# A change to a kernel

A Trainium2 kernel in raw Bass. Each change is traced through the code before it is run; then its result is given, and at the end why.

## The inputs

From the reference program:

~~~python
kernel_name = 'mk_seq_preln_d1_jaxref_r8_7f64cf'
_drawn_inputs = setup_inputs
def setup_inputs(seed: int=0):
    np.random.seed(seed)
    _w = jnp.asarray
    def _L0_attn_setup():
        import jax, jax.numpy as jnp
        import numpy as np
        B, S, D, H = (2, 256, 256, 16)
        HD = D // H
        def _alibi_slopes(num_heads):
            ratio = 2.0 ** (-8.0 / num_heads)
            return ratio ** jnp.arange(1, num_heads + 1, dtype=jnp.float32)
        key = jax.random.key(seed)
        ks = jax.random.split(key, 9)
        sd = 1.0 / np.sqrt(D)
        inp = {'x': jax.random.normal(ks[0], (B, S, D), dtype=jnp.float32)}
        for i, name in enumerate(['Wq', 'Wk', 'Wv', 'Wo']):
            inp[name] = jax.random.normal(ks[1 + i], (D, D), dtype=jnp.float32) * sd
        for i, name in enumerate(['bq', 'bk', 'bv', 'bo']):
            inp[name] = jax.random.normal(ks[5 + i], (D,), dtype=jnp.float32) * 0.02
        return inp
    _L0_attn_in = _L0_attn_setup()
    def _L0_ffn_setup():
        import jax, jax.numpy as jnp
        import numpy as np
        EPS = 1e-08
        def _quantize(w):
            gamma = jnp.mean(jnp.abs(w))
            return jnp.clip(jnp.round(w / (gamma + EPS)), -1.0, 1.0)
        def _bitlinear(x, w):
            return jnp.matmul(x, _quantize(w).T)
        key = jax.random.key(seed)
        k1, k2, k3, k4 = jax.random.split(key, 4)
        d, h = (256, 704)
        x = jax.random.normal(k1, (4, 256, d), dtype=jnp.float32)
        w1 = jax.random.normal(k2, (h, d), dtype=jnp.float32)
        w2 = jax.random.normal(k3, (h, d), dtype=jnp.float32)
        w3 = jax.random.normal(k4, (d, h), dtype=jnp.float32)
        return {'x': x, 'w1': w1, 'w2': w2, 'w3': w3}
    _L0_ffn_in = _L0_ffn_setup()
    _d = {'L0_attn_x': _L0_attn_in['x'], 'L0_attn_Wq': _L0_attn_in['Wq'], 'L0_attn_bq': _L0_attn_in['bq'], 'L0_attn_Wk': _L0_attn_in['Wk'], 'L0_attn_bk': _L0_attn_in['bk'], 'L0_attn_Wv': _L0_attn_in['Wv'], 'L0_attn_bv': _L0_attn_in['bv'], 'L0_attn_Wo': _L0_attn_in['Wo'], 'L0_attn_bo': _L0_attn_in['bo'], 'L0_ffn_w1': _L0_ffn_in['w1'], 'L0_ffn_w2': _L0_ffn_in['w2'], 'L0_ffn_w3': _L0_ffn_in['w3']}
    _x0 = _d['L0_attn_x']
    _d['L0_attn_x'] = jax.random.normal(jax.random.fold_in(jax.random.key(seed), 1), (1, 2048, 256), dtype=_x0.dtype)
    del _x0
    return _d
def setup_inputs(seed=0):
    import zlib
    import numpy as np
    out = dict(_drawn_inputs(seed))
    spreads = {}
    factors = {'L0_attn_bq': 6.572, 'L0_attn_bk': 8.0}
    for name, (base, spread) in spreads.items():
        noise = np.random.default_rng([zlib.crc32(name.encode()), seed]).standard_normal(out[name].shape)
        drawn = base * np.exp(spread * noise) if base else spread * noise
        out[name] = jnp.asarray(drawn.astype(out[name].dtype))
    for name, factor in factors.items():
        out[name] = (out[name] * factor).astype(out[name].dtype)
    return out
~~~

## The kernel

This version passes the check below. Parts that the changes do not touch are left out, as marked.

~~~python
import concourse.bass as bass
from concourse import mybir
from contextlib import ExitStack
def preln_layer(nc, x, Wq, bq, Wk, bk, Wv, bv, Wo, bo, w1, w2, w3, alibi, out):
    F32, F32R, BF16 = mybir.dt.float32, mybir.dt.float32r, mybir.dt.bfloat16
    ALU = mybir.AluOpType
    ACT = mybir.ActivationFunctionType
    AX = mybir.AxisListType
    _, T, D = x.shape
    FH = w1.shape[0]
    H = 16
    HD = D // H
    P = 128
    CH = 512
    NCH = T // CH
    TPC = CH // P
    G = 4
    NHG = H // G
    KT = D // P
    GM = NHG // KT
    FT = (FH + P - 1) // P
    FROWS = [min(P, FH - i * P) for i in range(FT)]
    HALF = CH // 2
    EPS = 1e-5
    QEPS = 1e-8
# ... lines 26 to 32 left out
    KSLOTS, QSLOTS, PSLOTS, KPOOL = 7, 3, 11, 5
    SBANKS, RING, SIDE_AFTER = 3, 4, 1
# ... lines 35 to 37 left out
    n_steps = [TPC * (c + 1) for c, _ in units]
    first_step = [sum(n_steps[:u]) for u in range(NU + 1)]
    NS = first_step[NU]
    phase0 = [first_step[c * NHG] for c in range(NCH)] + [NS]
    steps = [(u, j) for u in range(NU) for j in range(n_steps[u])]
# ... lines 43 to 50 left out
    def swap_step(u):
        v = u - 1
        return first_step[u] - (3 if n_steps[v] > TPC else 2)
# ... lines 54 to 58 left out
    def pre_groups(c):
        return ([("xT", c, k) for k in range(KT)] + [(w, c, m) for m in range(KT) for w in "kq"]
                + [("v", c, i) for i in range(TPC // 2)])
    weight_groups = [("w", i, k) for i in range(3) for k in range(2)]
    def post_groups(c):
        up = [[("up", c, h, m) for m in range(FT)] for h in range(2)]
# ... lines 65 to 85 stand in the diff
    def turn_weight(u, k):
        i, h, t = turn_of(u, k)
        return 0.16 + 0.44 * (1 if i < units[u][0] else (t + 1) / TPC)
    def vector_room(s):
        c, ph = units[steps[s][0]][0], s - phase0[units[steps[s][0]][0]]
        cost = SIDE_COST.get(side[s] and side[s][0], (0, 0))
# ... lines 92 to 94 left out
        if s in TERN_STEPS:
            room -= 1.5
        if c >= 1 and ph == POST_AT[c] + 3 or ph in (LN_AT[c], LN_AT[c] + 2):
            room -= 1.3
        if c >= 1 and ph == 5:
# ... lines 100 to 102 left out
    step_swap = [None] * NS
    for u in range(1, NU):
# ... lines 105 to 107 left out
        s, done = a, 0.0
        for k in range(n_turns(u)):
            while (done + weight[k] / 2) / sum(weight) > sum(room[:s - a + 1]) / sum(room):
                s += 1
# ... lines 112 to 124 stand in the diff
    order = head_groups + [g for g in side if g] + tail_groups
    number = {g: i for i, g in enumerate(order)}
    READS_LAST = {"gamma": "v", "ctxT": "v", "ctxB": "a", "xT": "a", "k": "a", "q": "a", "v": "v", "w": "a", "wo": "v",
                  "x2T": "v", "up": "v", "down": "v"}
    def reads_last(g):
        return "v" if g in head_splits else READS_LAST[g[0]]
    NHEAD, NTAIL0 = len(head_groups), len(order) - len(tail_groups)
# ... lines 132 to 138 stand in the diff
        e = reads_last(g)
        emptied.append((e, 1 + sum(reads_last(q) == e for q in order[:i])))
    def ring_groups(groups):
        return [("side", *g) for g in groups if in_s_bank[number[g]] == 0]
# ... lines 143 to 156 stand in the diff
    for use in ring_use:
        turns_to.append(turns_to[-1] + (use[0] == "turn"))
        ready_to.append(ready_to[-1] + (use[0] != "side"))
    splits = [g for g in order if g[0] in "kq"]
    split_no = {g: i for i, g in enumerate(splits)}
    halves = [g for g in order if g[0] in ("x2T", "up")]
    half_no = {g: i for i, g in enumerate(halves)}
    ups = [g for g in order if g[0] == "up"]
    up_no = {g: i for i, g in enumerate(ups)}
    parts = nc.dram_tensor("parts", (2, NCH, NHG, HD, 2, G, CH), F32, kind="Internal").ap()
    alibi_parts = nc.dram_tensor("alibi_parts", (2, H, T), F32, kind="Internal").ap()
    rden_dram = nc.dram_tensor("rden_dram", (NCH, H, CH), F32, kind="Internal").ap()
    ctx_dram = nc.dram_tensor("ctx_dram", (NCH, NHG, G, 32, CH), F32, kind="Internal").ap()
    es = ExitStack()
    with es:
# ... lines 172 to 176 left out
        qst = sb("qst", [P, QSLOTS, G, CH], F32R)
        probs = sb("probs", [P, PSLOTS, CH])
        vals = sb("vals", [P, T // P, H, VW])
        xin = sb("xin", [P, TPC, D])
        xnT = sb("xnT", [P, KT, CH])
        wq_s, wk_s, wv_s, wo_s = (sb(n, [P, KT, D]) for n in ("wq_s", "wk_s", "wv_s", "wo_s"))
        w1T, w2T = sb("w1T", [P, KT, FH], F32R), sb("w2T", [P, KT, FH], F32R)
        w3T = sb("w3T", [P, FT, D], F32R)
# ... lines 185 to 192 left out
        xn2 = work[:, 1024:2048].rearrange("p (t n) -> p t n", t=TPC)
        x1 = work[:, 2048:3072].rearrange("p (t n) -> p t n", t=TPC)
# ... lines 195 to 211 left out
        x2T = sb("x2T", [P, 2, KT, HALF], F32R)
# ... lines 213 to 222 left out
        st = sb("st", [P, TPC, 6])
        mv = sb("mv", [P, TPC, 2])
# ... lines 225 to 227 left out
        rstd = sb("rstd", [P, TPC])
# ... lines 229 to 243 left out
        def hT_of(g):
            return hT_last if g[1:3] == (NCH - 1, 1) else hT[:, :, :, :]
# ... lines 246 to 250 left out
        x_in = sem("x_in")
# ... lines 252 to 272 left out
        rstd_ok = sem("rstd_ok")
        xn0_ok = sem("xn0_ok")
        xn_ok = sem("xn_ok")
        xn2_ok = sem("xn2_ok")
# ... lines 277 to 279 left out
        side_ready = sem("side_ready")
# ... lines 281 to 287 left out
        q_in = [sem(f"q_in{i}") for i in range(QSLOTS)]
# ... lines 289 to 306 left out
        lo_ok = sem("lo_ok")
# ... lines 308 to 313 left out
        def need_ring_bank(eng, x):
# ... lines 315 to 317 left out
            elif i >= 0 and ring_use[i][0] == "swap":
                eng.wait_ge(mT_ok, ring_use[i][1] + 1)
# ... lines 320 to 332 left out
        def need_side(eng, g):
            eng.wait_ge(side_ready, number[g] + 1)
        def need_empty(eng, g):
            e, n = emptied[number[g]]
            eng.wait_ge(side_a if e == "a" else side_v, n)
        @block.sync
        def _(sp):
            def load_x(c):
                if c >= 1:
                    need_side(sp, ("xT", c - 1, KT - 1))
                sp.dma_start(xin[:, :, :], x[0, c * CH:(c + 1) * CH, :].rearrange("(t p) d -> p t d", p=P))\
                    .then_inc(x_in, 16)
            def load_x1(c):
# ... lines 346 to 351 left out
                sp.dma_start(x1_of(c), x[0, c * CH:(c + 1) * CH, :].rearrange("(t p) d -> p t d", p=P))\
                    .then_inc(x1_in if c < NCH - 1 else xlast_in, 16)
            def store_parts(g):
                i = split_no[g]
                w = 0 if g[0] == "q" else 1
                need_split(sp, g)
                for part in range(2):
                    sp.dma_start(parts[w, g[1], g[2] * GM:(g[2] + 1) * GM, :, part, :, :], hi_lo(i)[:, part, :])\
                        .then_inc(parts_out[i % 2], 16)
# ... lines 361 to 365 left out
            def load_k(n):
                v, i = pieces[n]
                parts_there("k", i, units[v][1])
                if n >= KSLOTS:
                    pu, pi = pieces[n - KSLOTS]
                    sp.wait_ge(scores_ready, G * (first_step[pu] + TPC * pi + TPC))
                if n < KPOOL:
                    sp.wait_ge(k_rows, n + 1)
                elif n < KSLOTS:
                    sp.wait_ge(k_rows_v, n - KPOOL + 1)
                hg = units[v][1]
                src = part_rows(1, i, hg).rearrange("d p h n -> (d p) (h n)")
                for b in range(2):
                    sp.dma_start(kst[b * P // 2:b * P // 2 + R_HALF, n % KSLOTS, :, :].bitcast(F32), src)\
                        .then_inc(k_in[n % KSLOTS], 16)
                alibi_rows(n)
            def load_q(v):
                c, hg = units[v]
                parts_there("q", c, hg)
                if v >= QSLOTS:
                    sp.wait_ge(scores_ready, G * first_step[v - QSLOTS + 1])
                if v < QSLOTS:
                    sp.wait_ge(q_rows, v + 1)
                for a in range(2):
                    src = part_rows(0, c, hg)[:, a:a + 1, :, :].rearrange("d a h n -> d a (h n)")
                    sp.dma_start(qst[a * P // 2:a * P // 2 + R_HALF, v % QSLOTS, :, :].bitcast(F32),
                                 src.to_broadcast([HD, 2, G * CH])).then_inc(q_in[v % QSLOTS], 16)
            def first_half(g, part):
# ... lines 394 to 398 left out
                src = hi_lo(i)[0:G * HD, part, :]
                for b in range(2):
                    row = b * P // 2 + part if g[0] == "k" else part * P // 2 + b
                    end = row // (P // 2) * (P // 2) + R_HALF
                    if g[0] == "k":
                        sp.dma_start(kst[row:end:2, 0, :, :].bitcast(F32), src).then_inc(k_in[0], 16)
                    else:
                        sp.dma_start(qst[row:end:2, 0, :, :].bitcast(F32), src).then_inc(q_in[0], 16)
# ... lines 407 to 423 left out
            def load_ctx(c):
                sp.wait_ge(ctx_out, 16 * (NHG * (c + 1) - (c == NCH - 1)))
# ... lines 426 to 434 left out
            def spread_rden(c):
# ... lines 436 to 442 left out
                for m in range(KT):
                    r, h0 = ctx_rows(c, m), m * P // HD
                    rows = rden_dram[c, h0:h0 + r // HD, :].rearrange("h (a n) -> h a n", a=1)
                    sp.dma_start(den_c[0:r, m, :], rows.to_broadcast([r // HD, HD, CH])).then_inc(ctx_in, 16)
            def store_out(c, h):
                need_empty(sp, ("down", c, h))
                t0 = c * CH + h * HALF
                sp.dma_start(out[0, t0:t0 + HALF, :].rearrange("(t p) d -> p t d", p=P), fin)\
                    .then_inc(out_done, 16)
            def load_raw(i, w):
# ... lines 453 to 455 left out
                sp.dma_start(w_rows[i][0:FH - full, FT - 1, :], w[full:FH, :]).then_inc(raw_in[i], 16)
            load_x(0)
            for dst, src in ((w_raw[0], Wk), (w_raw[1], Wq)):
                sp.dma_start(dst, src.rearrange("(k p) n -> p k n", p=P)).then_inc(wqk_in, 16)
            sp.dma_start(al[:, 0, :], alibi).then_inc(al_in, 16)
            sp.dma_start(wv_s[:, :, :], Wv.rearrange("(k p) n -> p k n", p=P)).then_inc(w_in, 16)
            sp.dma_start(bv_b[:, :], bv.rearrange("(a n) -> a n", a=1).to_broadcast([P, D])).then_inc(w_in, 16)
            sp.wait_ge(pad_ok, 1)
            load_raw(0, w1)
            for dst, src in ((bias_k, bk), (bq_raw, bq)):
                for hg in range(NHG):
                    p0 = hg % GM * G * HD
                    sp.dma_start(dst[p0:p0 + G * HD, hg // GM:hg // GM + 1],
                                 src[hg * G * HD:(hg + 1) * G * HD].rearrange("(h d o) -> d h o", d=HD, o=1),
# ... lines 470 to 472 left out
            for part in range(2):
                sp.dma_start(alibi_parts[part, :, :].rearrange("h (i n) -> (h i) n", n=H * T // P),
                             al[:, 1 + part, :]).then_inc(al_out, 16)
# ... lines 476 to 482 left out
            first_half(("q", 0, 0), 1)
            store_parts(("k", 0, 0))
            store_parts(("q", 0, 0))
            load_k(1)
# ... lines 487 to 501 stand in the diff
            for n in range(3, len(pieces)):
                v, i = pieces[n]
                c = units[v][0]
# ... lines 505 to 511 left out
            for v in range(3, NU):
                c = units[v][0]
                s = max(0, first_step[max(0, v - QSLOTS + 1)] - 1)
# ... lines 515 to 517 left out
            for s, (u, j) in enumerate(steps):
                c, hg = units[u]
                ph = s - phase0[c]
                g = side[s - 1] if s else None
                if g and g[0] in "kq":
                    store_parts(g)
                if g and g[0] == "down":
                    store_out(g[1], g[2])
                for v in q_at.get(s, []):
                    load_q(v)
                for n in k_at.get(s, []):
                    load_k(n)
# ... lines 530 to 549 left out
            sp.wait_ge(out_done, 16 * 2 * NCH)
        @block.gpsimd
        def _(pool):
            chain = [0]
            def link(ins):
                chain[0] += 1
                ins.then_inc(pself, 1)
                pool.wait_ge(pself, chain[0])
# ... lines 558 to 566 left out
            for i in range(2):
                ins = nc.gpsimd.memset(w_rows[i][FROWS[FT - 1]:P, FT - 1, :], 0.0)
            ins.then_inc(pad_ok, 1)
            pool.wait_ge(pad_ok, 1)
            link(nc.gpsimd.memset(ident[:, :], 0.0))
            ins = nc.gpsimd.affine_select(out=ident[:, :], in_=ident[:, :], compare_op=ALU.not_equal, fill=1.0,
                                          base=0, pattern=[[-1, P]], channel_multiplier=1)
            ins.then_inc(ident_ok, 1)
            pool.wait_ge(ident_ok, 1)
            def power(n, t0=0, t1=TPC):
                pool.wait_ge(var_ok, n)
                nc.gpsimd.tensor_tensor(rstd[:, t0:t1], ve[:, t0:t1], mhalf[:, t0:t1], ALU.pow).then_inc(rstd_ok, 1)
                pool.wait_ge(rstd_ok, n)
            def key_rows(n):
                nc.gpsimd.memset(kst[:, n, :, :].bitcast(F32), 1.0).then_inc(k_rows, 1)
                pool.wait_ge(k_rows, n + 1)
            def query_zeros(n):
                link(nc.gpsimd.memset(qst[:, n, :, :].bitcast(F32), 0.0))
            def query_ones(n):
                nc.gpsimd.memset(qst[R_ALIBI:R_ALIBI + 2, n, :, :].bitcast(F32), 1.0).then_inc(q_rows, 1)
                pool.wait_ge(q_rows, n + 1)
# ... lines 588 to 600 left out
            def add_bo(c):
# ... lines 602 to 607 left out
                for t in range(TPC):
                    ins = nc.gpsimd.tensor_tensor(x1_of(c)[:, t, :], x1_of(c)[:, t, :], bo_b[:, :], ALU.add)
                    ins.then_inc(xb_ok, 1)
                    pool.wait_ge(xb_ok, TPC * c + t + 1)
            def split_hidden(g):
                i, m, rows = up_no[g], g[3], FROWS[g[3]]
                need_empty(pool, g)
                if m == 0 and i >= FT:
                    need_side(pool, ("down", ups[i - 1][1], ups[i - 1][2]))
                nc.gpsimd.tensor_copy(hT_of(g)[0:rows, 0, m, :], hid[0:rows, i % 2, :]).then_inc(hi_ok, 1)
                pool.wait_ge(hi_ok, i + 1)
                nc.gpsimd.tensor_tensor(hT_of(g)[0:rows, 1, m, :], hid[0:rows, i % 2, :],
                                        hT_of(g)[0:rows, 0, m, :].bitcast(F32), ALU.subtract).then_inc(lo_ok, 1)
                pool.wait_ge(lo_ok, i + 1)
# ... lines 622 to 628 left out
            def split_lo(g):
                i = split_no[g]
                need_empty(pool, g)
                hi, lo = qk_hl[:, i % 2, 0, :], qk_hl[:, i % 2, 1, :]
                nc.gpsimd.tensor_tensor(lo.bitcast(F32R), qk_f[:, :], hi, ALU.subtract).then_inc(split_ok, 1)
                need_split(pool, g)
            key_rows(1)
            query_zeros(1)
            power(2)
# ... lines 638 to 650 stand in the diff
                ph = s - phase0[c]
                g = side[s]
                if on_diag[s]:
                    for h in range(G):
                        clear_future(s, h)
                    pool.wait_ge(causal_ok, G * diag_before[s + 1])
                if g and g[0] in "kq":
                    split_lo(g)
                if g and g[0] == "up":
                    split_hidden(g)
                if 0 <= s - 2 < KPOOL - QSLOTS:
                    key_rows(QSLOTS + s - 2)
                if c >= 1 and ph == (6 if c < NCH - 1 else 2):
                    add_bo(c - 1)
                if ph == NORM_AT[c]:
                    norm_ctx(c - 1)
                if ph == 2 and c == NCH - 1:
# ... lines 668 to 670 left out
                if (c >= 1 and ph == POST_AT[c] + 2) or ph == LN_AT[c] + 1:
# ... lines 672 to 676 left out
        def _(act):
            def side_op(g):
# ... lines 679 to 698 left out
                elif kind == "w":
# ... lines 700 to 703 left out
                    else:
                        src = wb[:, 0:3 * D].rearrange("p (t n) -> p t n", t=3)
# ... lines 706 to 710 left out
                    for dst, src in outs:
                        ins = nc.scalar.activation(dst, src, ACT.Identity, bias=minus1[0:dst.shape[0], :])
                    ins.then_inc(side_a, 1)
                elif kind == "ctxB":
                    need_side(act, g)
                    act.wait_ge(ctx_ok, KT * NCH)
# ... lines 717 to 724 left out
                elif kind == "up":
                    i, rows = up_no[g], FROWS[g[3]]
# ... lines 727 to 731 left out
            def exps(s, h):
# ... lines 733 to 738 left out
                nc.scalar.activation(probs[:, n % PSLOTS, q0:CH], pS[:, n % SBANKS, q0:CH], ACT.Exp)\
# ... lines 740 to 745 left out
            def size_of_weights(i):
                act.wait_ge(wsum_ok, i + 1)
                act.wait_ge(raw_in[i], 32)
                wr = w_rows[i].rearrange("p t n -> p (t n)")
                nc.scalar.activation(w_abs[:, 0:wr.shape[1]], wr, ACT.Abs, accum_out=wsum[:, i:i + 1])\
                    .then_inc(wsum_ok, 1)
            act.wait_ge(wqk_in, 32)
            for dst, src, scale in ((wk_s, w_raw[0], 1.0), (wq_s, w_raw[1], HD ** -0.5)):
                nc.scalar.activation(dst[:, :, :].rearrange("p k (m d h) -> p (k m) d h", m=NHG, d=HD),
                                     src.rearrange("p k (m h d) -> p (k m) d h", m=NHG, d=HD), ACT.Copy, scale=scale)\
                    .then_inc(w_by_dim, 1)
            for g in head_first[:KT]:
                side_op(g)
            act.wait_ge(bias_in, 16 * 2 * NHG)
            nc.scalar.mul(bias_q[:, :], bq_raw[:, :], HD ** -0.5).then_inc(wsum_ok, 1)
            act.wait_ge(wsum_ok, 1)
# ... lines 762 to 768 stand in the diff
            for s, (u, j) in enumerate(steps):
                for h in range(G):
                    exps(s, h)
                    if h == SIDE_AFTER and side[s]:
# ... lines 773 to 788 stand in the diff
                w = bank(g)
                if kind == "xT":
                    if g[1] >= 1:
                        pe.wait_ge(xn_ok, g[1])
                    for t in range(TPC):
                        if g[1] == 0:
                            pe.wait_ge(xn0_ok, t + 1)
                        ins = pe.transpose(w[:, t * P:(t + 1) * P], xin[:, t, g[2] * P:(g[2] + 1) * P], ident[:, :])
                elif kind in "kq":
# ... lines 798 to 810 stand in the diff
                                            start=k == 0, stop=k == KT - 1)
                elif kind == "gamma":
                    pe.wait_ge(wsum_ok, 4)
                    ins = pe.matmul(w[:, 0:3], ones, wsum[:, 0:3], start=True, stop=True)
                elif kind == "w":
                    wb = w.bitcast(BF16)
                    if g[1] == 0 or g[1] == 1:
                        pe.wait_ge(tern_ok, 3)
                        for t, r in enumerate(FROWS):
                            ins = pe.transpose(wb[:, t * P:t * P + r], tern_v[g[1]][0:r, t, g[2] * P:(g[2] + 1) * P],
                                               identb[0:r, 0:r])
                    else:
                        for i in range(3):
                            f = 3 * g[2] + i
                            r = FROWS[f]
                            for m in range(KT):
                                ins = pe.transpose(wb[0:r, i * D + m * P:i * D + (m + 1) * P],
                                                   tern_v[2][:, m, f * P:f * P + r], identb[:, :])
                elif kind == "ctxT":
                    pe.wait_ge(ctx_saved, NU)
                    for t in range(TPC):
                        ins = pe.transpose(w[:, t * P:(t + 1) * P], ctx_raw[:, t * P:(t + 1) * P], ident[:, :])
                elif kind == "ctxB":
                    need_empty(pe, ("ctxT",))
                    for t in range(TPC):
                        ins = pe.transpose(w[:, t * P:(t + 1) * P], ctx_n[:, t, :], ident[:, :])
                elif kind == "wo":
# ... lines 838 to 840 left out
                    if g[1] == NCH - 1:
                        need_empty(pe, ("ctxB",))
                    for i in range(2):
                        t = 2 * g[2] + i
                        for m in range(KT):
                            ins = pe.matmul(w[:, i * D:(i + 1) * D], ctx_c[:, m, t * P:(t + 1) * P], wo_s[:, m, :],
                                            start=m == 0, stop=m == KT - 1)
                elif kind == "x2T":
                    pe.wait_ge(xn2_ok, g[1] + 1 + (g[2] if g[1] == NCH - 1 else 0))
                    for k in range(KT):
                        for i in range(2):
                            ins = pe.transpose(w[:, k * HALF + i * P:k * HALF + (i + 1) * P],
                                               xn2[:, 2 * g[2] + i, k * P:(k + 1) * P], ident[:, :])
                elif kind == "up":
                    need_empty(pe, ("x2T", g[1], g[2]))
                    m, r = g[3], FROWS[g[3]]
                    for i, wT in enumerate((w1T, w2T)):
                        for k in range(KT):
                            for part in range(2):
                                ins = pe.matmul(w[0:r, i * HALF:(i + 1) * HALF], wT[:, k, m * P:m * P + r],
# ... lines 861 to 875 stand in the diff
                if k == 0:
                    pe.wait_ge(q_in[u % QSLOTS], q_loads(u))
                n = piece0[u] + i
                if h == 0 and t == 0:
# ... lines 880 to 883 left out
                pe.matmul(max_bank(x)[:, 0:N], qst[0:R_MAX, u % QSLOTS, h, t * P:(t + 1) * P],
                          kst[0:R_MAX, n % KSLOTS, h, 0:N], start=True, stop=True).then_inc(max_ready, 1)
            def swap_max(u):
                x = ("swap", u)
                need_ring_bank(pe, x)
                pe.wait_ge(nm_ok, u + 1)
                pe.transpose(max_bank(x)[0:2 * G * TPC, 0:P], nm_hl[:, :, :].rearrange("p a k -> p (a k)"), ident[:, :])\
                    .then_inc(max_ready, 1)
            def scores(s, h):
                u, j = steps[s]
                n = G * s + h
                if n >= SBANKS:
                    pe.wait_ge(probs_ready, n - SBANKS + 1)
# ... lines 897 to 901 left out
                pe.matmul(pS[:, n % SBANKS, q0:CH], kst[0:R_END, sl, h, b:b + P],
                          qst[0:R_END, u % QSLOTS, h, q0:CH], start=True, stop=True).then_inc(scores_ready, 1)
            def weighted(s):
# ... lines 905 to 908 left out
                for h in range(G):
# ... lines 910 to 913 left out
                    pe.matmul(pO[32 * h:32 * h + VW, q0:CH], vals[:, j, units[u][1] * G + h, :],
                              probs[:, (G * s + h) % PSLOTS, q0:CH], start=j == 0, stop=j == n_steps[u] - 1)\
# ... lines 916 to 918 left out
                pe.transpose(pM[:, 0, 0:P], ident[:, :], ident[:, :])
            for g in head_first:
                side_group(g)
            pe.wait_ge(const_ok, 1)
# ... lines 923 to 939 stand in the diff
                        max_turn(*use)
                    if h == SIDE_AFTER and side[s]:
                        side_group(side[s])
# ... lines 943 to 950 stand in the diff
            for g in tail_groups:
                side_group(g)
        @block.vector
        def _(dve):
            chain = [0]
            def link(ins):
                chain[0] += 1
                ins.then_inc(vself, 1)
                dve.wait_ge(vself, chain[0])
            def variances(src, t0, t1):
# ... lines 961 to 976 stand in the diff
            def split_head(g):
                i = split_no[g]
                dve.wait_ge(head_hi, i + 1)
                b = (bias_k if g[0] == "k" else bias_q)[:, g[2]:g[2] + 1]
                nc.vector.scalar_tensor_tensor(out=hi_lo(i)[:, 1, :].bitcast(F32R), in0=bank(g), scalar=b,
                                               in1=hi_lo(i)[:, 0, :], op0=ALU.add, op1=ALU.subtract)\
                    .then_inc(side_v, 1)
            def side_op(g):
                kind = g[0]
                if kind == "v":
                    need_side(dve, g)
                    t0 = g[1] * TPC + 2 * g[2]
                    for t in range(2):
                        ins = nc.vector.tensor_tensor(vals[:, t0 + t, :, 0:HD],
                                                      bank(g)[:, t * D:(t + 1) * D].rearrange("p (h d) -> p h d", h=H),
                                                      bv_b[:, :].rearrange("p (h d) -> p h d", h=H), ALU.add)
                    ins.then_inc(side_v, 1)
                elif kind == "wo":
# ... lines 995 to 997 left out
                    t0 = 2 * g[2]
                    rows = x1_of(g[1])
                    nc.vector.tensor_tensor(rows[:, t0:t0 + 2, :], bank(g).rearrange("p (t n) -> p t n", t=2),
                                            rows[:, t0:t0 + 2, :], ALU.add).then_inc(side_v, 1)
                    need_empty(dve, g)
                    variances(rows, t0, t0 + 2)
# ... lines 1004 to 1007 left out
                elif kind == "gamma":
                    need_side(dve, g)
                    for i, half in ((0, 0.5), (1, -0.5)):
                        ins = nc.vector.tensor_scalar(thr[:, i, 0:3], bank(g)[:, 0:3], half / (FH * D), half * QEPS,
                                                      ALU.mult, ALU.add)
                    ins.then_inc(side_v, 1)
                    need_empty(dve, g)
                elif kind == "ctxT":
                    need_side(dve, g)
                    src = bank(g).rearrange("p (x r) -> p x r", r=32)
                    link(nc.vector.reciprocal(rd[:, :], src[:, :, HD]))
                    for t in range(TPC):
                        by_head = rd[:, t * G:(t + 1) * G].rearrange("p (h o) -> p h o", o=1)
                        ins = nc.vector.tensor_tensor(ctx_n[:, t, P - G * HD:P].rearrange("p (h d) -> p h d", h=G),
                                                      src[:, t * G:(t + 1) * G, 0:HD],
                                                      by_head.to_broadcast([P, G, HD]), ALU.mult)
                    ins.then_inc(side_v, 1)
                elif kind == "x2T":
                    dve.wait_ge(half_a, half_no[g] + 1)
                    nc.vector.tensor_tensor(x2T_of(g)[:, 1, :, :], bank(g).rearrange("p (k n) -> p k n", k=KT),
                                            x2T_of(g)[:, 0, :, :].bitcast(F32), ALU.subtract).then_inc(side_v, 1)
                elif kind == "up":
                    i, m, rows = up_no[g], g[3], FROWS[g[3]]
                    dve.wait_ge(half_a, half_no[g] + 1)
                    if i >= 2:
                        dve.wait_ge(lo_ok, i - 1)
                    nc.vector.scalar_tensor_tensor(out=hid[0:rows, i % 2, :], in0=th[0:rows, i % 2, :], scalar=1.0,
                                                   in1=bank(g)[0:rows, HALF:CH], op0=ALU.add, op1=ALU.mult)\
                        .then_inc(side_v, 1)
                elif kind == "down":
# ... lines 1038 to 1041 left out
                    nc.vector.scalar_tensor_tensor(out=fin, in0=bank(g).rearrange("p (t n) -> p t n", t=2), scalar=0.5,
                                                   in1=x1_of(g[1])[:, 2 * g[2]:2 * g[2] + 2, :],
                                                   op0=ALU.mult, op1=ALU.add).then_inc(side_v, 1)
            def split_hidden(g):
                i, m, rows = up_no[g], g[3], FROWS[g[3]]
                need_empty(dve, g)
# ... lines 1048 to 1055 stand in the diff
                                        hT_of(g)[0:rows, 0, m, :].bitcast(F32), ALU.subtract).then_inc(lo_ok, 1)
            def max_turn(u, k):
                i, h, t = turn_of(u, k)
                x = ("turn", u, k)
# ... lines 1060 to 1063 left out
                dst = pm[:, u % 2, h * TPC + t, i:i + 1]
                if i < units[u][0]:
                    nc.vector.tensor_reduce(dst, bank, AX.X, ALU.max).then_inc(max_free, 1)
                else:
                    sc = bank[:, 0:(t + 1) * P]
                    nc.vector.tensor_tensor_reduce(out=sc, in0=sc, in1=mask[:, CH - (t + 1) * P:CH], scale=1.0,
                                                   scalar=NEG, op0=ALU.add, op1=ALU.max, accum_out=dst)\
                        .then_inc(max_free, 1)
            def negate(u):
                dve.wait_ge(max_free, turns_to[use_no[("turn", u, n_turns(u) - 1)] + 1])
                if u >= 1:
                    dve.wait_ge(max_ready, ready_to[use_no[("swap", u - 1)] + 1])
                link(nc.vector.tensor_reduce(nm[:, :], pm[:, u % 2, :, 0:units[u][0] + 1], AX.X, ALU.max, negate=True))
                link(nc.vector.tensor_scalar(nm_hl[:, 0, :].bitcast(F32R), nm[:, :], SHIFT, None, ALU.add))
                nc.vector.scalar_tensor_tensor(out=nm_hl[:, 1, :].bitcast(F32R), in0=nm[:, :], scalar=SHIFT,
                                               in1=nm_hl[:, 0, :], op0=ALU.add, op1=ALU.subtract).then_inc(nm_ok, 1)
            def split_max(u):
                x = ("swap", u)
                dve.wait_ge(max_ready, ready_to[use_no[x] + 1])
                if u >= 1:
                    dve.wait_ge(m_in, 16 * u)
                nc.vector.tensor_copy(mT[:, :], max_bank(x)[0:2 * G * TPC, 0:P]).then_inc(mT_ok, 1)
# ... lines 1086 to 1091 left out
            dve.wait_ge(x_in, 16)
            variances(xin, 0, TPC)
            var_eps()
            normalise(xin, xin, 1, each=xn0_ok)
# ... lines 1096 to 1098 left out
            nc.vector.tensor_tensor(al[:, 2, :].bitcast(F32R), al[:, 0, :], al[:, 1, :], ALU.subtract)\
# ... lines 1100 to 1105 left out
            dve.wait_ge(x_in, 32)
            variances(xin, 0, TPC)
            var_eps()
            split_head(("k", 0, 1))
            split_head(("q", 0, 1))
            normalise(xin, xin, 2).then_inc(xn_ok, 1)
            dve.wait_ge(w_in, 32)
            side_op(("v", 0, 0))
# ... lines 1114 to 1123 stand in the diff
                ph = s - phase0[c]
                for h in range(G):
                    for use in turns_after(s, h):
# ... lines 1127 to 1134 stand in the diff
                    if not second:
                        if n == 1:
                            dve.wait_ge(tern_ok, 1)
                        nc.vector.tensor_scalar(tern_v[i], w_rows[i], thr[:, 0, i:i + 1], None, ALU.is_gt)\
# ... lines 1139 to 1141 left out
                        nc.vector.scalar_tensor_tensor(out=tern_v[i], in0=w_rows[i], scalar=thr[:, 1, i:i + 1],
                                                       in1=tern_v[i], op0=ALU.is_ge, op1=ALU.add).then_inc(tern_ok, 1)
                if s == TERN_STEPS[-1] + 1:
                    dve.wait_ge(tern_ok, 3)
# ... lines 1146 to 1161 stand in the diff
                    link(nc.vector.memset(ctx_n[:, :, 0:P - G * HD], 0.0))
                if s + 1 < NS and step_swap[s + 1]:
                    negate(step_swap[s + 1])
            for g in tail_groups:
                side_op(g)
                if g in (("wo", NCH - 1, 0), ("x2T", NCH - 1, 0)):
                    h = int(g[0] == "x2T")
                    rstds += 1
                    normalise(xn2, x1_of(g[1]), rstds, 2 * h, 2 * h + 2).then_inc(xn2_ok, 1)
                if g[0] == "up":
# ... lines 1172 to 1199 left out
~~~

## The check

Each version is built for the chip and then run in the instruction-level simulator with its race detector on. The run must end, and the outputs must be finite and agree with the reference within bounds. A version can fail by a data race, a semaphore race, a deadlock, NaN or inf, wrong values, a read of memory that it has not written, or a refusal by the build. The simulator fills memory that was never written with NaN and refuses most reads of bytes that still belong to an earlier tile. The race detector takes semaphore waits and drains, with what follows from them, as order. Queue order serves between TensorE's matmuls and transposes, except in the row-tile case below; on another engine it does not order a compute instruction's write after an earlier compute instruction's read, whatever the distance. It also counts as data races, when nothing orders them, two engines on one PSUM bank and 32-partition quadrant, reads included; two matmuls from different row tiles of one tiling mode into one bank and quadrant; and two Pool instructions in which different Q7 cores both read or both write the same 16 partitions, the cores being counted from each operand's start partition. A wait on an engine's compute instruction covers its earlier compute instructions. Most reads of SBUF or PSUM bytes last written under another tensor's name are refused, padding included.

## Change 1, to the kernel above

~~~diff
--- before.py
+++ after.py
@@ -65,21 +65,21 @@
         if c == NCH - 1:
             return ([("wo", c, 0), ("wo", c, 1), ("x2T", c, 0)] + up[0][:2] + [("x2T", c, 1)] + up[0][2:]
                     + up[1][:2] + [("down", c, 0)] + up[1][2:] + [("down", c, 1)])
-        return ([("wo", c, 0), ("wo", c, 1), None, None, ("x2T", c, 0)] + up[0]
-                + [("x2T", c, 1), ("down", c, 0)] + up[1] + [None, None, ("down", c, 1)])
+        return ([("wo", c, 0), ("wo", c, 1), None, None, None, ("x2T", c, 0)] + up[0]
+                + [("x2T", c, 1), ("down", c, 0)] + up[1] + [None, ("down", c, 1)])
     POST_AT, NORM_AT = [None, 10, 22, 41], [None, 8, 19, 39]
     late = [("up", NCH - 2, 1, FT - 2), ("up", NCH - 2, 1, FT - 1), ("down", NCH - 2, 1)]
     side = [None] * NS
     for c in range(NCH):
         lst = pre_groups(c + 1) if c + 1 < NCH else []
         if c == 0:
-            lst = lst[6:] + [None, ("gamma",)] + [None] * 6
+            lst = [None, lst[6], lst[7], ("gamma",), None, lst[4], None, lst[5], None, None]
         lst = lst + (weight_groups if c == 0 else [None] * (POST_AT[c] - len(lst)) + post_groups(c - 1))
         for i, g in enumerate(lst):
             if g and g not in late:
                 side[phase0[c] + i] = g
     LN_AT = {0: 12, 1: 27, 2: -9, 3: -9}
-    TERN_STEPS, EARLY_TURNS = range(4, 10), 2
+    TERN_STEPS, EARLY_TURNS = range(4, 10), [3, 2, 2, 2, 2]
     SIDE_COST = {"xT": (0.9, 0), "k": (1.7, 0), "q": (1.7, 0), "v": (1.7, 0.6), "w": (0.4, 0), "wo": (1.7, 1.4), "gamma": (0.4, 0.3),
                  "x2T": (0.4, 0.6), "up": (0.9, 0.4), "down": (2.6, 0.6)}
     STEP_COST = 1.0, 1.7
@@ -112,13 +112,21 @@
             step_turns[s].append((u, k))
             done += weight[k]
         step_swap[b] = u
+    def swap_after(s, h):
+        if h == 0 and s and step_swap[s - 1] and n_steps[step_swap[s - 1] - 1] > TPC:
+            return step_swap[s - 1]
+        if h == G - 1 and step_swap[s] and n_steps[step_swap[s] - 1] == TPC:
+            return step_swap[s]
+        return None
     def turns_after(s, h):
         t = step_turns[s]
         return t[(len(t) * h + G - 1) // G:(len(t) * (h + 1) + G - 1) // G]
     head_first = pre_groups(0)[:-1]
-    head_between = {3 + 2 * i: g for i, g in enumerate(pre_groups(0)[-1:] + pre_groups(1)[:6])}
-    head_groups = head_first + list(head_between.values())
+    V01, XT, K10, Q10 = pre_groups(0)[-1], pre_groups(1)[:KT], ("k", 1, 0), ("q", 1, 0)
+    head_between = {3: (V01, 0), 5: (V01, 1), 6: (XT[0], None), 7: (XT[1], None), 10: (K10, 0), 12: (K10, 1), 15: (Q10, 0)}
+    head_groups = head_first + [V01, *XT, K10, Q10]
     head_splits = [g for g in head_first if g[0] in "kq"]
+    HEAD_BANKS = [0, 1, 2, 3, 0, 1, 2, 3, 0, 1, 2, 1]
     WARM_UP = 30
     post = post_groups(NCH - 1)
     tail_groups = [("ctxT",), late[0], ("ctxB",), late[1], *post[0:2], late[2], *post[2:]]
@@ -132,7 +140,7 @@
     in_s_bank, prev_user, emptied = [], [], []
     last = {}
     for i, g in enumerate(order):
-        b = (i if i < NHEAD else i - NTAIL0 if i >= NTAIL0 else 0) % (1 + SBANKS)
+        b = HEAD_BANKS[i] if i < NHEAD else (i - NTAIL0) % (1 + SBANKS) if i >= NTAIL0 else 0
         in_s_bank.append(b)
         prev_user.append(last.get(b) if b else None)
         last[b] = i
@@ -143,14 +151,14 @@
     ring_use = ring_groups(head_first)
     for k in range(n_turns(0)):
         ring_use += [("turn", 0, k)]
-        ring_use += ring_groups([head_between[k]] if k in head_between else [])
+        ring_use += ring_groups([head_between[k][0]] if k in head_between and not head_between[k][1] else [])
     ring_use += [("swap", 0)]
     for s in range(NS):
         for h in range(G):
             ring_use += [("turn", *use) for use in turns_after(s, h)]
             if h == SIDE_AFTER and side[s]:
                 ring_use += [("side", *side[s])]
-        ring_use += [("swap", step_swap[s])] if step_swap[s] else []
+            ring_use += [("swap", swap_after(s, h))] if swap_after(s, h) else []
     ring_use += ring_groups(tail_groups)
     use_no = {x: i for i, x in enumerate(ring_use)}
     turns_to, ready_to = [0], [0]
@@ -487,15 +495,13 @@
             load_q(1)
             store_parts(("k", 0, 1))
             store_parts(("q", 0, 1))
-            store_parts(("k", 1, 0))
-            store_parts(("q", 1, 0))
             load_m(0)
-            store_parts(("k", 1, KT - 1))
-            store_parts(("q", 1, KT - 1))
+            load_k(2)
+            load_q(2)
+            store_parts(K10)
+            store_parts(Q10)
             load_raw(1, w2)
             sp.dma_start(w_rows[2], w3.rearrange("(t p) n -> p t n", p=P)).then_inc(raw_in[2], 32)
-            load_k(2)
-            load_q(2)
             sp.dma_start(wo_s[:, :, :], Wo.rearrange("(k p) n -> p k n", p=P)).then_inc(wo_in, 16)
             sp.dma_start(bo_b[:, :], bo.rearrange("(a n) -> a n", a=1).to_broadcast([P, D])).then_inc(wo_in, 16)
             k_at, q_at = {}, {}
@@ -638,13 +644,10 @@
             pool.wait_ge(xn_ok, 1)
             query_ones(1)
             key_rows(2)
-            for g in pre_groups(1)[2:6]:
-                split_lo(g)
-            for n in range(2, QSLOTS):
-                query_zeros(n)
-                query_ones(n)
-            for n in range(3, QSLOTS):
-                key_rows(n)
+            query_zeros(2)
+            query_ones(2)
+            split_lo(K10)
+            split_lo(Q10)
             powers = 2
             for s, (u, j) in enumerate(steps):
                 c = units[u][0]
@@ -762,7 +765,7 @@
             for g in head_first[KT:KT + len(head_splits)]:
                 side_op(g)
             size_of_weights(0)
-            for g in head_between.values():
+            for g in (*XT, K10, Q10):
                 side_op(g)
             for i in range(2):
                 act.wait_ge(parts_out[i], PART_DMAS * 16 * 2)
@@ -773,16 +776,19 @@
                         side_op(side[s])
                 if j == 0 and u >= 1:
                     save_ctx(u - 1)
-                if s < 2:
-                    size_of_weights(1 + s)
+                if s in (1, 2):
+                    size_of_weights(s)
             save_ctx(NU - 1)
             for g in tail_groups:
                 side_op(g)
         @block.tensor
         def _(pe):
-            def side_group(g):
+            def side_group(g, piece=None):
                 kind = g[0]
-                if in_s_bank[number[g]] == 0:
+                own = range(2) if piece is None else [piece]
+                if piece == 1:
+                    pass
+                elif in_s_bank[number[g]] == 0:
                     need_ring_bank(pe, ("side", *g))
                 elif prev_user[number[g]] is not None:
                     need_empty(pe, order[prev_user[number[g]]])
@@ -798,13 +804,13 @@
                     need_empty(pe, ("xT", g[1], KT - 1))
                     if g[1:] == (0, 0):
                         pe.wait_ge(w_by_dim, 1 if kind == "k" else 2)
-                    for k in range(KT):
+                    for k in own:
                         ins = pe.matmul(w, (wk_s if kind == "k" else wq_s)[:, k, g[2] * P:(g[2] + 1) * P],
                                         xnT[:, k, :], start=k == 0, stop=k == KT - 1)
                 elif kind == "v":
                     if g[1:] == (0, 0):
                         pe.wait_ge(w_in, 32)
-                    for i in range(2):
+                    for i in own:
                         t = 2 * g[2] + i
                         for k in range(KT):
                             ins = pe.matmul(w[:, i * D:(i + 1) * D], xnT[:, k, t * P:(t + 1) * P], wv_s[:, k, :],
@@ -861,15 +867,15 @@
                                                 x2T_of(g)[:, part, k, :], start=k == 0 and part == 0,
                                                 stop=k == KT - 1 and part == 1)
                 elif kind == "down":
-                    for i in range(2):
-                        for f in range(FT):
-                            if i == 0:
-                                pe.wait_ge(lo_ok, up_no[("up", g[1], g[2], f)] + 1)
-                            for part in range(2):
-                                ins = pe.matmul(w[:, i * D:(i + 1) * D], hT_of(g)[:, part, f, i * P:(i + 1) * P],
-                                                w3T[:, f, :], start=f == 0 and part == 0,
-                                                stop=f == FT - 1 and part == 1)
-                ins.then_inc(side_ready, 1)
+                    for f, i in [(f, i) for i in range(2) for f in range(FT - 1)] + [(FT - 1, i) for i in range(2)]:
+                        if i == 0:
+                            pe.wait_ge(lo_ok, up_no[("up", g[1], g[2], f)] + 1)
+                        for part in range(2):
+                            ins = pe.matmul(w[:, i * D:(i + 1) * D], hT_of(g)[:, part, f, i * P:(i + 1) * P],
+                                            w3T[:, f, :], start=f == 0 and part == 0 and i == 0,
+                                            stop=f == FT - 1 and part == 1 and i == 1)
+                if piece != 0:
+                    ins.then_inc(side_ready, 1)
             def max_turn(u, k):
                 i, h, t = turn_of(u, k)
                 c = units[u][0]
@@ -923,17 +929,19 @@
             for k in range(n_turns(0)):
                 max_turn(0, k)
                 if k in head_between:
-                    side_group(head_between[k])
+                    side_group(*head_between[k])
             swap_max(0)
+            side_group(Q10, 1)
             pe.wait_ge(rows_ok, 1)
-            for g in head_groups:
-                if in_s_bank[number[g]] > 0:
-                    need_empty(pe, g)
             for s, (u, j) in enumerate(steps):
-                early = EARLY_TURNS if j == 0 and u <= NHG else 0
+                early = EARLY_TURNS[u] if j == 0 and u <= NHG else 0
                 for h in range(early):
                     for use in turns_after(s, h):
                         max_turn(*use)
+                if s == 0:
+                    for g in head_groups:
+                        if in_s_bank[number[g]] > 0:
+                            need_empty(pe, g)
                 for h in range(G):
                     scores(s, h)
                     for use in turns_after(s, h) if h >= early else ():
@@ -943,8 +951,8 @@
                     if h == 2 and s and s % 2 == 0:
                         weighted(s - 2)
                         weighted(s - 1)
-                if step_swap[s]:
-                    swap_max(step_swap[s])
+                    if swap_after(s, h):
+                        swap_max(swap_after(s, h))
             weighted(NS - 2)
             weighted(NS - 1)
             pe.wait_ge(probs_ready, G * NS)
@@ -961,16 +969,20 @@
                 for t in range(t0, t1):
                     ins = nc.vector.bn_stats(st[:, t, :], src[:, t, :])
                 link(ins)
+                means(t0, t1)
+            def means(t0, t1):
                 for t in range(t0, t1):
                     ins = nc.vector.bn_aggr(mv[:, t, :], st[:, t, :])
                 link(ins)
             def var_eps(t0=0, t1=TPC):
                 nc.vector.tensor_scalar(ve[:, t0:t1], mv[:, t0:t1, 1], EPS, None, ALU.add).then_inc(var_ok, 1)
+            def scale_row(dst, src, t):
+                return nc.vector.tensor_scalar(dst[:, t, :], src[:, t, :], mv[:, t, 0:1], rstd[:, t:t + 1],
+                                               ALU.subtract, ALU.mult)
             def normalise(dst, src, n, t0=0, t1=TPC, each=None):
                 dve.wait_ge(rstd_ok, n)
                 for t in range(t0, t1):
-                    ins = nc.vector.tensor_scalar(dst[:, t, :], src[:, t, :], mv[:, t, 0:1], rstd[:, t:t + 1],
-                                                  ALU.subtract, ALU.mult)
+                    ins = scale_row(dst, src, t)
                     if each is not None:
                         ins.then_inc(each, 1)
                 return ins
@@ -1048,8 +1060,8 @@
                 dve.wait_ge(lo_ok, i)
                 if m == 0 and g[1:3] == (NCH - 1, 0):
                     need_side(dve, ("down", ups[i - 1][1], ups[i - 1][2]))
-                if m == FT - 1 and g[1:3] == (NCH - 1, 1):
-                    nc.vector.memset(hT_of(g)[rows:P, :, m, :].bitcast(F32), 0.0)
+                if m == 0 and g[1:3] == (NCH - 1, 1):
+                    nc.vector.memset(hT_of(g)[FROWS[FT - 1]:P, :, FT - 1, :].bitcast(F32), 0.0)
                 nc.vector.tensor_copy(hT_of(g)[0:rows, 0, m, :], hid[0:rows, i % 2, :]).then_inc(hi_ok, 1)
                 dve.wait_ge(hi_ok, i + 1)
                 nc.vector.tensor_tensor(hT_of(g)[0:rows, 1, m, :], hid[0:rows, i % 2, :],
@@ -1114,10 +1126,9 @@
             dve.wait_ge(const_ok, 1)
             for k in range(n_turns(0)):
                 max_turn(0, k)
-                if head_between.get(k) == ("v", 0, 1):
-                    side_op(("v", 0, 1))
             negate(0)
             split_max(0)
+            side_op(V01)
             rstds = 2
             for s, (u, j) in enumerate(steps):
                 c = units[u][0]
@@ -1127,8 +1138,28 @@
                         max_turn(*use)
                     if h == SIDE_AFTER and side[s]:
                         side_op(side[s])
-                if step_swap[s]:
-                    split_max(step_swap[s])
+                    if swap_after(s, h):
+                        split_max(swap_after(s, h))
+                    if c >= 1 and ph == POST_AT[c] + 3:
+                        if h == 0:
+                            rstds += 1
+                            dve.wait_ge(rstd_ok, rstds)
+                        ins = scale_row(xn2, x1, h)
+                        if h == TPC - 1:
+                            ins.then_inc(xn2_ok, 1)
+                    if ph == LN_AT[c]:
+                        if h == 0:
+                            dve.wait_ge(x_in, 16 * (c + 3))
+                        ins = nc.vector.bn_stats(st[:, h, :], xin[:, h, :])
+                        if h == TPC - 1:
+                            link(ins)
+                    if ph == LN_AT[c] + 2:
+                        if h == 0:
+                            rstds += 1
+                            dve.wait_ge(rstd_ok, rstds)
+                        ins = scale_row(xin, xin, h)
+                        if h == TPC - 1:
+                            ins.then_inc(xn_ok, 1)
                 if s in TERN_STEPS:
                     n, second = divmod(s - TERN_STEPS[0], 2)
                     i = (2, 0, 1)[n]
@@ -1146,16 +1177,9 @@
                     nc.vector.memset(vals[:, T // P // 2:T // P, :, HD:VW], 1.0).then_inc(gt_ok, 1)
                 if ph == 5 and c >= 1:
                     invert(c - 1)
-                if c >= 1 and ph == POST_AT[c] + 3:
-                    rstds += 1
-                    normalise(xn2, x1, rstds).then_inc(xn2_ok, 1)
                 if ph == LN_AT[c]:
-                    dve.wait_ge(x_in, 16 * (c + 3))
-                    variances(xin, 0, TPC)
+                    means(0, TPC)
                     var_eps()
-                if ph == LN_AT[c] + 2:
-                    rstds += 1
-                    normalise(xin, xin, rstds).then_inc(xn_ok, 1)
                 if u == NU - 1 and j == 5:
                     invert(c)
                 if u == NU - 1 and j == 6:
~~~

### Trace

1. Hunks in order.
 - `post_groups` gains a None before x2T and loses one later; `side` for c=0 is re-laid; EARLY_TURNS becomes a list.
 - `swap_after` places swaps. The head groups drop to twelve, with pieces and HEAD_BANKS.
 - `ring_use` follows these changes.
 - SP reorders stores and loads (parts, kst, qst). Pool splits only K10 and Q10 early.
 - ACT sizes weights after steps 1 and 2. PE gets `piece`, a new "down" loop, and the moved `need_empty` loop.
 - DVE spreads bn_stats and the row scaling over h, moves V01, moves the hT pad memset, and moves split_max.

2. Are the side slots filled legally? `pre_groups(1)` is xT0, xT1, k10, q10, k11, q11, v10, v11. The list for c=0 has ten entries: None, v10, v11, gamma, None, k11, None, q11, None, None. With six weight groups that is 16, the chunk's step count. Together with head XT0, XT1, K10 and Q10, each group appears once. `post_groups` keeps 22 entries: wo at 0 and 1, x2T at 5, up at 6 to 11, x2T 12, down 13, up 14 to 19, down 21. Chunk 1 runs 10..31 of 32, chunk 2 22..43 of 48, chunk 3 41..62 of 64.

3. Do the head counts match? `order` begins with seven head_first groups (0..6), then V01=7, XT0=8, XT1=9, K10=10, Q10=11. PE increments `side_ready` at V01 piece 1 (turn 5), XT0 (6), XT1 (7), K10 piece 1 (12), and Q10 piece 1 after the swap: values 8, 9, 10, 11, 12, equal to number+1. Piece 0 increments nothing. On DVE, `side_v` comes from four head splits, v00, then V01, before v10; `side_a` order is XT0, XT1, K10, Q10. `emptied` agrees.

4. Are the head banks safe? V01 is in bank 3 after q00; K10 in bank 2 after v00; Q10 in bank 1 after XT1. `prev_user` gives those, and piece 0 waits on them. Piece 1 passes the wait but follows on the same queue, and no other group enters its bank between. K10 piece 0 has start, piece 1 has stop; swaps and turns use pM banks, so they clear no bits there. V01 piece 1 starts again over a finished piece 0: only bits are cleared, as the Trainium skill's PSUM page says.

5. Can XT overwrite xnT while V01 reads it? ACT evacuates XT0 only after `side_ready` 9, and V01 finishes at 8 on PE. XT0 is in bank 0, and `not head_between[k][1]` adds it to the ring after turn 6; XT1 has bank 1 and adds nothing. Ring and PE orders agree.

6. Does hoisting three steps' worth of turns break the ring? At s=0 PE issues turns for h=0,1,2 first, while `ring_use` would put a side group after h=1. `side[0]` is None, and `swap_after(0, 0)` is None because s is 0. For u=1..4 the value is 2, so turns h=0,1 precede the side group in both lists. A swap at h=0 would conflict with early=2, but it needs n_steps > 4, so u >= 5, and it lands at first_step[u]-2, not at j==0. `EARLY_TURNS[u]` is indexed only for u <= 4, five entries.

7. Do the late swaps agree on all engines? PE order inside h is turns, side, swap; DVE is turns, side, split; the ring is the same. `negate` stays at the end of the step before `step_swap`, ahead of the swap, and the next negate waits for `ready_to` of this one. SP's load_m in the loop is left out; a wait there for `mT_ok` is met by PE at h=0 of the following step, whose printed loads were scheduled steps before.

8. The `need_empty` loop is now after the early turns. These write ring banks only, and the waits still precede `scores(0, 0)`. V01 on DVE, now after split_max, needs only `side_ready` 8, so no cycle; its vals are covered by this same PE wait.

9. SP: load_m(0) now precedes the store of K10. It needs the swap, hence K10's matmuls and XT's evacuation, but not K10's store. load_k(2) and load_q(2) need k01 and q01 stored and `k_rows`, `q_rows` at 3; Pool supplies these before its splits. K10 (split number 4) keeps parity 0, and stores remain k00, q00, k01, q01, K10, Q10, k11, q11. k11 is stored at s=6 and q11 at s=8; unit 6's query load is at step 15 or later, after both. Its key piece n=9 has to wait for unit 2's scores, which end with step 11. ACT's own wait on `parts_out` for reused slots is left out.

10. Pool: with QSLOTS=3 the removed loops ran only n=2, now written out. split_lo(k11) runs at s=5 and q11 at s=7 through the existing `g[0] in "kq"` branch.

11. Gamma: `size_of_weights` 1 and 2 end after steps 1 and 2; gamma at step 3 waits for `wsum_ok` 4. ACT reaches it without PE's gamma. w_abs's location is left out.

12. "down": is the second column half right with one start? FT=6. Order: f=0..4 for i=0, f=0..4 for i=1, then f=5 for both. The start clears the whole 2 KiB bank over all four quadrants, so the first i=1 matmul finds clear bits and overwrites, then adds. This is the idiom of the Trainium skill's PSUM page for groups on disjoint columns. Each f is waited for at i=0, before its i=1 use.

13. The hT pad memset at m=0 covers rows 64..127 of f=5; the later copy writes rows 0..63, and `lo_ok` increments after it on DVE cover it for PE. hT_last's placement is left out, but m=0 of that tensor is written at the same moment.

14. DVE statistics: the four bn_stats run at h=0..3 and the last is linked, so `means` sees all. Could a wo group overwrite st or mv between? LN steps are 12 (weight group) and 27 (post index 17, up), so no. At LN+2 and POST+3 the rows wait for `rstd_ok` at h=0; Pool's power is one step earlier and its `var_ok` comes from the end of the LN step or wo. The counter rises once per use, at POST+3=13 and LN+2=29 in chunk 1. x2T at index 5 follows `xn2_ok` from index 3. xin is scaled in place per row, and bn_stats' reads were covered by the link. The x_in wait is now at h=0; x chunk 2's load needs only XT1, though its SP step is left out.

15. Weighing: every printed count, bank and order closes. The riskiest access is the interleaved "down" accumulation, closed by `start=f == 0 and part == 0 and i == 0`, together with the hoisted turns closed by `side[0]` being None. What remains is aliasing in lines not shown, which gives no positive fault. The forecast is a pass.

Verdict before the run: it passes the check (chance of passing: 80 in 100).

### Result

The version passed the check.

## Why change 1 passed

A near version deadlocked:

~~~text
DeadlockException: Deadlock detected!
simulate(): machine quiescent with 18 timeline(s) still parked — deadlock:
  core 0 I-112: parked on SemWait { wait: SyncWait { sync_type: semaphore, id: 153, ant_name: Some("mT_ok"), wait_mode: sem_ge_imm, wait_value: Some(1), wait_reg: None }, receive_overhead_ns: 0 }
  core 0 I-1492: parked on SemWait { wait: SyncWait { sync_type: semaphore, id: 131, ant_name: Some("side_ready"), wait_mode: sem_ge_imm, wait_value: Some(12), wait_reg: None }, receive_overhead_ns: 4 }
[cut]
~~~

From that version to this one:

~~~diff
--- before.py
+++ after.py
@@ -127,4 +127,5 @@
     head_groups = head_first + [V01, *XT, K10, Q10]
     head_splits = [g for g in head_first if g[0] in "kq"]
+    HEAD_BANKS = [0, 1, 2, 3, 0, 1, 2, 3, 0, 1, 2, 1]
     WARM_UP = 30
     post = post_groups(NCH - 1)
@@ -140,5 +141,5 @@
     last = {}
     for i, g in enumerate(order):
-        b = (i if i < NHEAD else i - NTAIL0 if i >= NTAIL0 else 0) % (1 + SBANKS)
+        b = HEAD_BANKS[i] if i < NHEAD else (i - NTAIL0) % (1 + SBANKS) if i >= NTAIL0 else 0
         in_s_bank.append(b)
         prev_user.append(last.get(b) if b else None)
@@ -872,6 +873,6 @@
                         for part in range(2):
                             ins = pe.matmul(w[:, i * D:(i + 1) * D], hT_of(g)[:, part, f, i * P:(i + 1) * P],
-                                            w3T[:, f, :], start=f == 0 and part == 0,
-                                            stop=f == FT - 1 and part == 1)
+                                            w3T[:, f, :], start=f == 0 and part == 0 and i == 0,
+                                            stop=f == FT - 1 and part == 1 and i == 1)
                 if piece != 0:
                     ins.then_inc(side_ready, 1)
~~~

The tightest place is the head of the kernel, where PE, DVE and the first swap depend on one another. DVE now runs `side_op(V01)` only after `split_max(0)`, so V01's bank is emptied only after PE has issued `swap_max(0)`. PE issues Q10's first piece after turn 15, before that swap.

`HEAD_BANKS = [0, 1, 2, 3, 0, 1, 2, 3, 0, 1, 2, 1]` gives Q10, index 11, bank 1. Its previous user is XT1, index 9, which ACT empties without needing the swap.

The near version used `i` modulo 4. Q10 then took bank 3, whose previous user is V01, index 7. PE's `need_empty` for V01 waits on `side_v`, DVE waits in `split_max(0)` for the swap, and the swap stands behind PE's wait. The message fits. One instruction is parked on `mT_ok` at 1, likely the SP load of the maxima. Another is parked on `side_ready` at 12, Q10's number plus one, likely ACT. The wait of PE itself is in the cut part. The rule comes from the code: a bank's next user may not wait, ahead of the swap, for a reader that is queued behind it.

On a chip. No chip run of this version is shown, and a pass in the simulator leaves that open.

The trace in hindsight. The forecast was right. Step 4 decided it: it put Q10 in bank 1 after XT1, but did not ask whether XT1's reader can finish before the swap.

Step 8 is false in "needs only `side_ready` 8, so no cycle". In DVE's order V01 also needs `split_max(0)`, hence PE's swap; the cycle is absent because no PE wait before `swap_max(0)` asks for V01's emptying. Step 6 is false in "three steps' worth of turns": they are the turns of h=0, 1 and 2 of step 0 alone. Step 7 is false in "met by PE at h=0 of the following step": `mT_ok` is raised by DVE's copy in `split_max`, after PE's swap, and where the unit before has only four steps the swap stands at h=3 of the same step.

Step 15 ranked the "down" sums as riskiest; that reason is sound, but the head bank order was the other close risk. Steps 7, 9, 11, 13 and 14 leaned on left-out lines; the pass settles those doubts for the simulator only.

To carry over. When a bank's reader is moved behind another operation on its engine, list every later group given that bank, and check that none of them waits for the reader before the operation it now stands behind has been issued.
